# A change to a kernel

A Trainium2 kernel in raw Bass. Each change is traced through the code before it is run; then its result is given, and at the end why.

## The inputs

The reference program's inputs, by name, type and shape:

~~~text
L0_attn_a_x: float32 [4, 512, 128]
L0_attn_a_in_proj_w: float32 [256, 128]
L0_attn_a_conv_w: float32 [128, 8]
L0_attn_a_conv_b: float32 [128]
L0_attn_a_x_proj_w: float32 [40, 128]
L0_attn_a_dt_proj_w: float32 [128, 8]
L0_attn_a_dt_proj_b: float32 [128]
L0_attn_a_A_log: float32 [128, 16]
L0_attn_a_D_param: float32 [128]
L0_attn_a_out_proj_w: float32 [128, 128]
L0_attn_a_ln1_g: float32 [128]
L0_attn_a_ln1_b: float32 [128]
L0_attn_a_ln2_g: float32 [128]
L0_attn_a_ln2_b: float32 [128]
L0_attn_a_w1: float32 [512, 128]
L0_attn_a_b1: float32 [512]
L0_attn_a_w2: float32 [128, 512]
L0_attn_a_b2: float32 [128]
L0_attn_b_ln1_g: float32 [128]
L0_attn_b_ln1_b: float32 [128]
L0_attn_b_Wqkv: float32 [128, 384]
L0_attn_b_bqkv: float32 [384]
L0_attn_b_Wo: float32 [128, 128]
L0_attn_b_bo: float32 [128]
L0_attn_b_ln2_g: float32 [128]
L0_attn_b_ln2_b: float32 [128]
L0_attn_b_W1: float32 [128, 512]
L0_attn_b_b1: float32 [512]
L0_attn_b_W2: float32 [512, 128]
L0_attn_b_b2: float32 [128]
L0_ffn_gate_w: float32 [128, 24]
L0_ffn_gate_b: float32 [24]
L0_ffn_w1: float32 [24, 128, 512]
L0_ffn_b1: float32 [24, 512]
L0_ffn_w2: float32 [24, 512, 128]
L0_ffn_b2: float32 [24, 128]
~~~

## The kernel

This version passes the check below. Parts that the changes do not touch are left out, as marked.

~~~python
from contextlib import ExitStack
import numpy as np
import concourse.bass as bass
from concourse import mybir
P = 128
D = 128
NB = 4
T = 512
TT = T // P
NT = NB * TT
NS = 16
NCONV = 8
# ... lines 13 to 32 left out
LEAD = 4
# ... lines 34 to 40 left out
AX_X = mybir.AxisListType.X
class Core:
    def __init__(self, nc, ctx, io, out):
        self.nc, self.ctx, self.io, self.out = nc, ctx, io, out
        self.bank = ctx.enter_context(nc.psum_tensor("bank", [P, 8, T], F32))
        self.X = self.sb("X", [P, NT, D])
        self.rows0 = self.sb("rows0", [P, NT, ROW])
        self.XN = self.rows0[:, :, 0:D]
        self.UN = self.sb("UN", [P, NT, D])
        self.ident = self.sb("ident", [P, P])
        self.identb = self.sb("identb", [P, P], BF16)
        self.half = self.sb("half", [P, NT])
# ... lines 53 to 57 left out
        self.results = nc.dram_tensor("results", ((TOPK * NT + SLOT_TILES) * P, D), F32).ap()
        self.consts_in = self.sem("consts_in")
        self.work = self.sb("work", [P, 2 * NB, T])
        self.gate = self.sb("gate", [P, TOPK, NT])
# ... lines 62 to 70 left out
    def sem(self, name, ctx=None):
        return (ctx or self.ctx).enter_context(self.nc.semaphore(name))
    def tiles(self, k):
        return self.bank[:, k, :].rearrange("p (t n) -> p t n", n=P)
class Stage:
    def __init__(self, core, tag):
        self.core, self.tag, self.ctx = core, tag, ExitStack()
# ... lines 78 to 80 left out
    def sem(self, name):
        s = self.core.sem(f"{self.tag}_{name}", self.ctx)
        self.sems.append(s)
        return s
# ... lines 85 to 88 left out
    def part(self, tag):
# ... lines 90 to 106 left out
        self.st, self.tag = st, tag
    def sb(self, name, shape, dt=F32):
        return self.st.sb(f"{self.tag}_{name}", shape, dt)
    def sem(self, name):
        return self.st.sem(f"{self.tag}_{name}")
    def lead(self, name):
        return self.st.lead(f"{self.tag}_{name}")
class Norm:
    def __init__(self, st, name, of=None):
        self.again = of is not None
        self.stats = of.stats if of else st.sb(name + "_stats", [P, NT, 6])
        self.mv = of.mv if of else st.sb(name + "_mv", [P, NT, 2])
        self.ve = st.sb(name + "_ve", [P, NT])
        self.rs = st.sb(name + "_rs", [P, NT])
        self.negmean = st.sb(name + "_negmean", [P, NT])
        self.shift = st.sb(name + "_shift", [P, NT])
# ... lines 123 to 127 left out
        self.normed = st.sem(name + "_normed")
# ... lines 129 to 137 left out
def norm_apply(v, ln, src, dst, b):
    v.wait_ge(ln.mean_var_ready, b * TT + TT)
    v.wait_ge(ln.rstd_ready, b + 1)
    for i in range(b * TT, b * TT + TT):
        v.tensor_scalar(dst[:, i, :], src[:, i, :], ln.mv[:, i, 0:1], ln.rs[:, i:i + 1],
                        ALU.subtract, ALU.mult).then_inc(ln.normed, 1)
def norm_scalar(act, ln, src, dst, b):
    act.wait_ge(ln.shift_ready, b + 1)
    for i in range(b * TT, b * TT + TT):
        act.activation(dst[:, i, :], src[:, i, :], ACT.Identity, bias=ln.shift[:, i:i + 1],
                       scale=ln.rs[:, i:i + 1]).then_inc(ln.normed, 1)
# ... lines 149 to 162 left out
def combine(v, core, added, b, layer):
    tiles = range(b * TT, b * TT + TT)
    v.wait_ge(core.back_in[b], 16 * TOPK * layer)
    for k in range(TOPK):
        if k:
            v.wait_ge(added[0], b * TT + TT)
        for i in tiles:
            v.scalar_tensor_tensor(out=core.X[:, i, :], in0=core.back[k][:, i, :], scalar=core.gate[:, k, i:i + 1],
                                   in1=core.X[:, i, :], op0=ALU.mult, op1=ALU.add).then_inc(added[k], 1)
class Experts:
    def __init__(self, core, st, layer, ln_in, room):
        self.core, self.layer, self.ln_in = core, layer, ln_in
        st = self.st = st.part(f"e{layer}")
        sb, sem, lead = st.sb, st.sem, st.lead
# ... lines 177 to 181 left out
        self.numbers = sb("numbers", [P, TOPK, NT])
# ... lines 183 to 186 left out
        self.expert = sb("expert", [P, NT, TOPK])
        self.joined = sb("joined", [P, 2, NE])
        self.carry = sb("carry", [P, NB + 1, NE], BF16)
        self.slotf, self.slot = sb("slotf", [P, NT, TOPK]), sb("slot", [P, NT, TOPK], U32)
# ... lines 191 to 197 left out
        self.gdiff, self.gexp, self.gsum = (sb(n, [P, NT]) for n in ("gdiff", "gexp", "gsum"))
# ... lines 199 to 206 left out
        self.score, self.best, self.best_at = scratch(NT, NE), scratch(NT, 8), scratch(NT, 8, dt=U32)
# ... lines 208 to 260 left out
    def sync(self, sp):
        e, core = self, self.core
        sp.wait_ge(core.sent, 16 * TOPK * NT * e.layer)
# ... lines 264 to 275 left out
        for b in range(NB):
            for k in range(TOPK):
                sp.dma_start(core.back[k][:, b * TT:b * TT + TT, :],
                             results[:, k * NT + b * TT:k * NT + b * TT + TT, :]).then_inc(core.back_in[b], 16)
        if e.layer == 2:
            for b in range(NB):
                sp.wait_ge(e.added[1], b * TT + TT)
                sp.dma_start(core.out[b].rearrange("(t p) d -> p t d", p=P), core.X[:, b * TT:b * TT + TT, :])\
                    .then_inc(e.stored, 16)
            sp.wait_ge(e.stored, 16 * NB)
    def send(self, g, b, k):
# ... lines 287 to 291 left out
        if k == 0:
            g.wait_ge(e.ln_in.normed, b * TT + TT)
# ... lines 294 to 299 left out
        e, core = self, self.core
# ... lines 301 to 305 left out
    def copy(self, act, b):
# ... lines 307 to 309 left out
        act.activation(e.xT[:, b % 2, :], e.core.bank[:, e.T_BANK, :], ACT.Identity).then_inc(e.xT_ready, 1)
        act.activation(e.rows1[:, b * TT:b * TT + TT, 0:D], e.core.XN[:, b * TT:b * TT + TT, :],
                       ACT.Identity).then_inc(e.rows1_ready, 1)
    def scalar(self, act):
        e, core = self, self.core
# ... lines 315 to 376 left out
    def vector(self, v):
        e, core, X, XF = self, self.core, self.core.X, self.core.XN
# ... lines 379 to 388 left out
        v.tensor_tensor(e.tile_start[:], e.tile_end[:], e.ntile[:], ALU.subtract).then_inc(e.route_end, 1)
# ... lines 390 to 393 left out
        v.scalar_tensor_tensor(out=e.begun[:], in0=e.tile_start[:], scalar=number, in1=e.terms[:, 0, :],
                               op0=ALU.is_le, op1=ALU.subtract).then_inc(e.route_end, 1)
# ... lines 396 to 409 left out
        v.tensor_tensor(e.gdiff[:], e.best[:, :, 1], e.best[:, :, 0], ALU.subtract).then_inc(e.gdiff_ready, 1)
# ... lines 411 to 416 left out
        for j in range(SLOT_TILES + 3):
# ... lines 418 to 441 left out
            if 0 <= j - SKIP_AT < NT:
                v.tensor_tensor(X[:, j - SKIP_AT, :], X[:, j - SKIP_AT, :], XF[:, j - SKIP_AT, :], ALU.add)\
                    .then_inc(e.skip_added, 1)
        v.wait_ge(e.gate_step, 3)
        v.wait_ge(e.skip_added, NT)
# ... lines 447 to 450 left out
    def turn(self, pe, b):
        e, core = self, self.core
# ... lines 453 to 455 left out
        pe.wait_ge(e.ln_in.normed, b * TT + TT)
# ... lines 457 to 461 left out
        e, core = self, self.core
# ... lines 463 to 484 left out
        e, core = self, self.core
# ... lines 486 to 520 left out
def mamba(core, st):
    nc, io, bank, X = core.nc, core.io, core.bank, core.X
# ... lines 523 to 541 left out
    spare = core.UN[:].rearrange("p t d -> p (t d)")
# ... lines 543 to 547 left out
    sz_rows1, bc_xT, dx_tiles = st.sb("sz_rows1", [P, NT * ROW]), st.sb("bc_xT", [P, 2 * T]), st.sb("dx_tiles", [P, AHEAD * ROW + 2 * FB * P])
# ... lines 549 to 553 left out
    UN, UT = token_major(work[:, 0:NB, :]), work[:, NB:2 * NB, :]
    EXPV, RELU = work[:, 0:NB, :], work[:, NB:2 * NB, :]
    hc = core.UN[:].rearrange("p (b t) d -> p b (t d)", t=TT)
# ... lines 557 to 573 left out
    ln_x, ln_1, ln_2, ln_next = (Norm(st, n) for n in ("ln_x", "ln_1", "ln_2", "ln_next"))
# ... lines 575 to 587 left out
    with nc.Block() as block:
        W_LOADS = 12
        @block.sync
        def _(sp):
            for b in range(NB):
                sp.dma_start(X[:, b * TT:b * TT + TT, :], io["x"][b].rearrange("(t p) d -> p t d", p=P)).then_inc(x_in[b], 16)
# ... lines 594 to 627 left out
        def _(g):
# ... lines 629 to 632 left out
            for ln in (ln_x, ln_1):
                for b in range(NB):
                    norm_pool(g, core, ln, b)
            g.wait_ge(ln_x.normed, NT)
            g.wait_ge(w_in, 16 * W_LOADS)
            g.tensor_tensor(X[:], X[:], b2[:].unsqueeze(1).to_broadcast([P, NT, D]), ALU.add).then_inc(b2_added, 1)
# ... lines 639 to 651 left out
            for b in range(NB):
                g.tensor_tensor(X[:, b * TT:b * TT + TT, :], X[:, b * TT:b * TT + TT, :],
# ... lines 654 to 667 left out
        def _(act):
            st.set_leads(act)
            for b in range(NB):
                norm_scalar(act, ln_x, X, X1, b)
# ... lines 672 to 674 left out
            def turned(b):
                act.wait_ge(un_turned, b + 1)
                act.activation(UT[:, b, :], bank[:, b, :], ACT.Identity, bias=vec[:, LN1B:LN1B + 1],
                               scale=vec[:, LN1G:LN1G + 1]).then_inc(uT_ready, 1)
            def projected(b):
# ... lines 680 to 682 left out
                act.activation(xpad[:, NCONV - 1:], bank[:, 4, :], ACT.Identity).then_inc(xpad_ready, 1)
# ... lines 684 to 714 left out
            for k in range(NB * NS):
# ... lines 716 to 718 left out
                if on_pool(k + 2):
                    act.wait_ge(b_ready, LEAD + k + 3)
                    act.activation(dbx[3], bank[:, 4 + k % 2, :], ACT.Identity).then_inc(b_copied, 1)
                act.wait_ge(c_ready, LEAD + k + 1)
                act.wait_ge(hc_ready, LEAD + k - 1)
                act.activation(c_sb[:, k % 2, :], bank[:, 6 + k % 2, :], ACT.Identity).then_inc(c_copied, 1)
            def turned_xa(b):
                act.wait_ge(xa_turned, LEAD + b + 1)
                act.activation(UT2[:, b, :], bank[:, b, :], ACT.Identity, bias=vec[:, LN2B:LN2B + 1],
                               scale=vec[:, LN2G:LN2G + 1]).then_inc(xaT_ready, 1)
            act.wait_ge(proj_ready, NB)
            norm_scalar(act, ln_2, XA, UN2, 0)
            for b in range(1, NB):
                norm_scalar(act, ln_2, XA, UN2, b)
# ... lines 733 to 749 left out
        def _(v):
            for b in range(NB):
                v.wait_ge(x_in[b], 16)
                norm_stats(v, ln_x, X, b)
# ... lines 754 to 758 left out
            for b in range(NB):
                v.wait_ge(ln_x.normed, b * TT + TT)
                norm_stats(v, ln_1, X1, b)
                if b >= 1:
                    norm_apply(v, ln_1, X1, UN, b - 1)
            norm_apply(v, ln_1, X1, UN, NB - 1)
            def split(b):
# ... lines 766 to 770 left out
                v.tensor_tensor(rest[:], bank[0:96, 3, :], BC[:, b, :], ALU.subtract).then_inc(split_step, 1)
# ... lines 772 to 775 left out
                v.tensor_tensor(BC[64:96, b, :], rest[64:96, :], mid[64:96, :], ALU.subtract).then_inc(bc_split, 1)
# ... lines 777 to 789 left out
            v.scalar_tensor_tensor(out=EXPV, in0=DX[:], scalar=1.0, in1=EXPV,
                                   op0=ALU.subtract, op1=ALU.subtract).then_inc(delta_step, 1)
            v.wait_ge(delta_step, 1)
            v.wait_ge(relu_ready, LEAD + NB)
            v.tensor_tensor(RELU, RELU, EXPV, ALU.subtract).then_inc(delta_step, 1)
# ... lines 795 to 834 left out
            def finish(b):
                v.wait_ge(ffn_ready, LEAD + b + 1)
                v.tensor_tensor(X[:, b * TT:b * TT + TT, :], X[:, b * TT:b * TT + TT, :], core.tiles(b % 2),
                                ALU.add).then_inc(x_done, 1)
                v.wait_ge(x_done, LEAD + b + 1)
                norm_stats(v, ln_next, X, b)
            for b in range(NB):
# ... lines 842 to 844 left out
                norm_apply(v, ln_next, X, core.XN, b)
# ... lines 846 to 851 left out
        def _(pe):
            pe.wait_ge(w_in, 16 * W_LOADS)
            pe.wait_ge(core.consts_in, 16)
            def turn(b):
                pe.wait_ge(ln_1.normed, b * TT + TT)
                for t in range(TT):
                    tr = pe.transpose(core.tiles(b)[:, t, :], UN[:, b * TT + t, :], core.ident[:])
# ... lines 859 to 936 left out
            def turn_xa(b):
                pe.wait_ge(ln_2.normed, b * TT + TT)
# ... lines 939 to 971 left out
            e.grade(pe, 1)
            feed_forward(3, 1)
            e.rank(pe, 1)
            for b in range(2, NB):
                e.turn(pe, b)
                e.grade(pe, b)
                e.rank(pe, b)
            e.tensor(pe)
def attention(core, st):
    nc, io, bank, X = core.nc, core.io, core.bank, core.X
    UNITS = NB * NH // 4
    ROWS = 6 * HD
    Q_PARTS = ((0, 0, 0), (1, 1), (2,))
    K_PARTS = ((0, 1, 2), (0, 1), (0,))
    PLACED = len(Q_PARTS)
    SCALE = 1.0 / float(np.sqrt(HD))
    ROT = (7, 0)
    stacks = nc.dram_tensor("stacks", (2, NB, NH, ROWS, T), BF16).ap()
    vec = st.sb("vec", [P, 6])
    LN1G, LN1B, LN2G, LN2B, BQ, BK = range(6)
    wqkv = st.sb("wqkv", [P, 3 * D])
    bv = st.sb("bv", [P, D])
    rot = st.sb("rot", [P, P])
    turn_odd = st.sb("turn_odd", [P, 2, T])
    cos, sin = turn_odd[:, 0, :], turn_odd[:, 1, :]
    wo = st.sb("wo", [P, D])
    bo, b2 = st.sb("bo", [P, D]), st.sb("b2", [P, D])
    w1, b1 = st.sb("w1", [P, FF]), st.sb("b1", [P, FB])
    w2 = st.sb("w2", [P, FB, D])
    hide = st.sb("hide", [P, 2, 2, P], BF16)
    XB = core.XN
    v_tiles = st.sb("v_tiles", [P, AHEAD * ROW + 2 * FB * P])
    V = v_tiles[:, 0:NT * D].rearrange("p (t d) -> p t d", d=D)
    A = st.sb("A", [P, NT, D])
    turned = st.sb("turned", [P, 2, T])
    uT = [turned[:, p, :] for p in range(2)]
    front = st.sb("front", [P, 5 * T])
    qk = front[:, 3 * T:].rearrange("p (x n) -> p x n", n=T)
    tabs = st.sb("tabs", [P, NE * D])
    hT = [core.work[:, NB * p:NB * p + NB, :] for p in range(2)]
    ropes = A[:].rearrange("p (b t) d -> p b (t d)", t=TT)
    side, turnedqk = ([x[:, 2 * i:2 * i + 2, :] for x in (ropes, hT[1])] for i in range(2))
    va = [tabs[:, (4 + p) * T:(5 + p) * T].rearrange("p (t h c) -> p t h c", h=4, c=32) for p in range(2)]
    peak = [st.sb(f"peak{p}", [P, TT, 2, 2]) for p in range(2)]
    shift = [st.sb(f"shift{p}", [P, TT, 2, 64], BF16) for p in range(2)]
    low = [turned[:, 1, p * T // 2:(p + 1) * T // 2].bitcast(BF16) for p in range(2)]
    low_turned = bank[:, 6, 0:T // 2].bitcast(BF16)
    spread = st.sb("spread", [P, 4, P], BF16)
    UN = core.UN
    un_halves = UN[:].rearrange("p t d -> p (t d)").rearrange("p (k a n) -> p k a n", k=2, a=2)
    prob = [un_halves[:, 0], un_halves[:, 1], hT[1][:, 0:2, :], hT[1][:, 2:4, :], turn_odd[:]]
    token_major = lambda x: x.rearrange("p b (t d) -> p (b t) d", d=D)
    oT = turned[:, 0, :]
    rsum = st.sb("rsum", [P, TT, 4])
    aT = uT
    XA = V
    spaces = [tabs[:, 0:4 * T].bitcast(BF16).rearrange("p (s n) -> p s n", n=T), hT[0][:].rearrange("p f n -> p (f n)").bitcast(BF16)
              .rearrange("p (s n) -> p s n", n=T)]
    QS, KS = ([spaces[q // 2][:, 4 * (q % 2) + 2 * x:4 * (q % 2) + 2 * x + 2, :] for q in range(4)] for x in range(2))
    parts = [front[:, 0:3 * T].bitcast(BF16).rearrange("p (i n) -> p i n", n=T), hT[0][:].rearrange("p f n -> p (f n)").bitcast(BF16)
             .rearrange("p (i n) -> p i n", n=T)]
    part = [[[parts[p][:, 3 * x + i, :] for i in range(3)] for x in range(2)] for p in range(2)]
    qkv_in, rope_in, w_in = st.sem("qkv_in"), st.sem("rope_in"), st.sem("w_in")
    low_set, va_set = st.sem("low_set"), st.sem("va_set")
    ln_0, ln_2, ln_next = (Norm(st, n) for n in ("ln_0", "ln_2", "ln_next"))
    ln_1 = Norm(st, "ln_1", of=ln_0)
    added = [st.sem("first_added"), st.sem("second_added")]
    un_turned, uT_ready, q_ready, k_ready = map(st.lead, ("un_turned", "uT_ready", "q_ready", "k_ready"))
    qk_ready, rot_ready, v_ready, v_kept = map(st.lead, ("qk_ready", "rot_ready", "v_ready", "v_kept"))
    cos_ready, sin_ready, rope_ready = map(st.lead, ("cos_ready", "sin_ready", "rope_ready"))
    part_ready = [st.sem(f"part_ready{x}") for x in range(2)]
    part_out = [[st.sem(f"part_out{x}_{p}") for p in range(2)] for x in range(2)]
    unit_in = [st.sem(f"unit_in{q}") for q in range(4)]
    va_ready = st.lead("va_ready")
    peak_scored, peak_read = st.lead("peak_scored"), st.lead("peak_read")
    scored, exp_ready = map(st.lead, ("scored", "exp_ready"))
    shift_hi, shift_ready = st.lead("shift_hi"), st.lead("shift_ready")
    shift_turned, low_ready = st.lead("shift_turned"), st.lead("low_ready")
    av_done = [st.lead(f"av_done{n}") for n in range(3)]
    oT_ready, oT_turned, rsum_ready, a_ready = map(st.lead, ("oT_ready", "oT_turned", "rsum_ready", "a_ready"))
# ... lines 1052 to 1058 stand in the diff
    ACROSS, FIRST, LAST = (0, 1), 2, 4
    group = lambda a, n=ROWS: slice(64 * a, 64 * a + n)
    scores_of = lambda q, k: FIRST + 2 * ((q + k) % 2)
    def sweep(eng, prepare, step):
        prepare()
        for q in range(4):
            step(q, 0, q, 2, first=(q == 0))
        with eng.Fori(1, UNITS // 4 - 1) as i:
            for q in range(4):
                step(i * 4 + q, i, q, 2)
        for q in range(4):
            step(UNITS - 4 + q, UNITS // 4 - 1, q, min(2, 3 - q))
    def after(i, q, n):
        return i + (q + n) // 4, (q + n) % 4
    W_LOADS = 8
    UT = A[:].rearrange("p (b t) d -> p b (t d)", t=TT)
    plain = A[:].rearrange("p t d -> p (t d)")
    spare = UN[:].rearrange("p t d -> p (t d)")
    room = dict(scratch=spare, w1b=spare, rows1=front[:, 0:NT * ROW], xT=turn_odd[:].rearrange("p a n -> p (a n)"), b2all=tabs[:],
                xs=v_tiles[:, 0:AHEAD * ROW], hid=v_tiles[:, AHEAD * ROW:], ysb=plain[:, 0:4 * D], xsT=plain[:, 4 * D:6 * D])
    e = Experts(core, st, 2, ln_next, room)
    with nc.Block() as block:
        @block.sync
        def _(sp):
            for dst, name in ((vec, "vec_b"), (wqkv, "wqkv")):
                sp.dma_start(dst[:], io[name]).then_inc(qkv_in, 16)
            sp.dma_start(bv[:], io["bv"].partition_broadcast(P)).then_inc(qkv_in, 16)
            for dst, name in ((rot, "rot"), (cos, "cos"), (sin, "sin")):
                sp.dma_start(dst[:], io[name]).then_inc(rope_in, 16)
            for dst, name in ((hide, "hide"), (spread, "spread"),
                              (wo, "wo"), (w1, "b_w1"), (b1, "b_b1_t")):
                sp.dma_start(dst[:], io[name]).then_inc(w_in, 16)
            for dst, name in ((bo, "bo"), (b2, "b_b2")):
                sp.dma_start(dst[:], io[name].partition_broadcast(P)).then_inc(w_in, 16)
            sp.dma_start(w2[:], io["b_w2"].rearrange("(f p) n -> p f n", p=P)).then_inc(w_in, 16)
            e.load_tables(sp)
            placed = stacks.rearrange("x b h (d r) n -> x (b h d) r n", d=HD)
            def keep(b, p):
                for x, runs in ((0, Q_PARTS), (1, K_PARTS)):
                    sp.wait_ge(part_ready[x], b + 1)
                    r = 0
                    for run in runs:
                        n, i = len(run), 3 * x + run[0]
                        src = parts[p][:, i:i + n, :] if run[0] < run[-1] else parts[p][:, i, :].unsqueeze(1).to_broadcast([P, n, T])
                        sp.dma_start(placed[x, b * P:b * P + P, r:r + n, :], src).then_inc(part_out[x][p], 16)
                        r += n
            flat = stacks.rearrange("x b h r n -> x (b h) r n")
            def load(u, q):
                for x, S in ((0, QS), (1, KS)):
                    src = flat[x, bass.ds(u * 4, 4)].rearrange("(a s) r n -> a r s n", a=2)
                    for a in range(2):
                        sp.dma_start(S[q][64 * a:64 * a + ROWS, :, :], src[a]).then_inc(unit_in[q], 16)
            keep(0, 0)
            keep(1, 1)
            for x in range(2):
                sp.wait_ge(part_out[x][0], 16 * PLACED)
            load(0, 0)
            keep(2, 0)
            load(1, 1)
            keep(3, 1)
            for x in range(2):
                for p in range(2):
                    sp.wait_ge(part_out[x][p], 16 * PLACED * 2)
            load(2, 2)
            load(3, 3)
            with sp.Fori(0, UNITS // 4 - 1) as i:
                for q in range(4):
                    u = i * 4 + q
                    sp.wait_ge(scored, LEAD + STEPS * u + STEPS)
                    load(u + 4, q)
            sp.wait_ge(proj_ready, 1)
            e.load_bias(sp)
            e.sync(sp)
        @block.gpsimd
        def _(g):
            def times_cos(b):
                g.wait_ge(qk_ready, LEAD + 2 * b + 2)
                if b == 1:
                    g.wait_ge(added[1], NT)
                for x in range(2):
                    g.wait_ge(rope_ready, LEAD + 2 * b + x - 3)
                    g.tensor_tensor(side[b % 2][:, x, :], qk[:, x, :], cos[:], ALU.mult).then_inc(cos_ready, 1)
            norm_pool(g, core, ln_1, 0)
            norm_pool(g, core, ln_1, 1)
            norm_pool(g, core, ln_1, 2)
            g.wait_ge(rope_in, 16 * 3)
            times_cos(0)
            norm_pool(g, core, ln_1, 3)
            times_cos(1)
            norm_pool(g, core, ln_0, 0)
            norm_pool(g, core, ln_0, 1)
            times_cos(2)
            norm_pool(g, core, ln_0, 2)
            norm_pool(g, core, ln_0, 3)
            times_cos(3)
            for p in range(2):
                g.memset(shift[p][:], 0.0).then_inc(low_set, 1)
                g.memset(va[p][:], 0.0).then_inc(va_set, 1)
            g.wait_ge(va_set, 2)
            for p in range(2):
                g.memset(va[p][:, :, :, HD:HD + 1], 1.0).then_inc(va_set, 1)
            g.wait_ge(va_set, 4)
            g.wait_ge(v_kept, LEAD + NB)
            def values(u, p):
                tile0, col0 = u // 4 * TT, u % 4 * 32
                apart(g, core)
                g.tensor_copy(va[p][:, :, :, 0:HD],
                              V[:, bass.ds(tile0, TT), bass.ds(col0, 32)].rearrange("p t (h d) -> p t h d", d=HD))\
                    .then_inc(va_ready, 1)
            def add_bias(b):
                for B, bias in ((XB, bo), (X, b2)):
                    t = slice(b * TT, b * TT + TT)
                    g.tensor_tensor(B[:, t, :], B[:, t, :], bias[:].unsqueeze(1).to_broadcast([P, TT, D]), ALU.add)\
                        .then_inc(bias_added, 1)
# ... lines 1173 to 1178 stand in the diff
                g.wait_ge(av_done[2], LEAD + u + 1)
                values(u + 2, p)
            for u in range(NB):
                step(u, u % 2, bias=u)
            with g.Fori(2, UNITS // 2 - 1) as i:
                for p in range(2):
                    step(i * 2 + p, p)
            for b in range(NB):
                norm_pool(g, core, ln_2, b)
            g.wait_ge(bias_added, 2 * NB)
            for b in range(NB):
                g.tensor_tensor(X[:, b * TT:b * TT + TT, :], X[:, b * TT:b * TT + TT, :],
                                XA[:, b * TT:b * TT + TT, :], ALU.add).then_inc(xa_added, 1)
            norm_pool(g, core, ln_next, 0)
            norm_pool(g, core, ln_next, 1)
            e.send(g, 0, 0)
            norm_pool(g, core, ln_next, 2)
            e.send(g, 0, 1)
            e.send(g, 1, 0)
            norm_pool(g, core, ln_next, 3)
            e.send(g, 1, 1)
            for b in range(2, NB):
                for k in range(TOPK):
                    e.send(g, b, k)
            e.gpsimd(g)
        @block.scalar
        def _(act):
            st.set_leads(act)
            def keep_uT(b):
                act.wait_ge(un_turned, LEAD + b + 1)
                act.wait_ge(v_ready, LEAD + b - 1)
                act.activation(uT[b % 2][:], bank[:, b, :], ACT.Identity, bias=vec[:, LN1B:LN1B + 1],
                               scale=vec[:, LN1G:LN1G + 1]).then_inc(uT_ready, 1)
            def keep_qk(b):
                for x in range(2):
                    act.wait_ge((q_ready, k_ready)[x], LEAD + b + 1)
                    act.wait_ge(cos_ready, LEAD + 2 * b + x - 1)
# ... lines 1216 to 1251 stand in the diff
                act.activation(low[p][:], low_turned, ACT.Identity).then_inc(low_ready, 1)
            def keep_output(u):
                act.wait_ge(av_done[2], LEAD + u + 1)
                act.wait_ge(oT_turned, LEAD + u)
                act.activation(oT[:], bank[:, 7, :], ACT.Identity).then_inc(oT_ready, 1)
            def prepare():
                keep_shift(0, 0)
            def step(u, i, q, more, first=False):
                for k in range(STEPS):
                    act.wait_ge(scored, LEAD + STEPS * u + k + 1)
                    act.wait_ge(av_done[k // 2], LEAD + u)
                    f = scores_of(q, k)
                    act.activation(prob[k], bank[:, f:f + 2, :], ACT.Exp, scale=SCALE).then_inc(exp_ready, 1)
                    if k == 1 and not first:
                        keep_output(u - 1)
                if more:
                    keep_shift(u + 1, 1 - q % 2)
            sweep(act, prepare, step)
            keep_output(UNITS - 1)
            act.preload_act_table(ACT.Gelu)
            act.wait_ge(w_in, 16 * W_LOADS)
            for b in range(NB):
                act.wait_ge(at_turned, b + 1)
                if b >= 2:
                    act.wait_ge(proj_ready, b - 1)
                act.activation(aT[b % 2][:], bank[:, b, :], ACT.Identity).then_inc(aT_ready, 1)
            act.wait_ge(proj_ready, NB)
            def turned_xa(b):
                act.wait_ge(xa_turned, LEAD + b + 1)
                act.activation(UT[:, b, :], bank[:, b, :], ACT.Identity, bias=vec[:, LN2B:LN2B + 1],
                               scale=vec[:, LN2G:LN2G + 1]).then_inc(xaT_ready, 1)
            act.wait_ge(a_ready, LEAD + UNITS)
            norm_scalar(act, ln_2, XA, UN, 0)
            for b in range(1, NB):
                norm_scalar(act, ln_2, XA, UN, b)
                turned_xa(b - 1)
            def bend(b):
                act.wait_ge(ffn_ready, LEAD + b - 1)
                for f in range(FB):
                    act.wait_ge(h1_ready, LEAD + FB * b + f + 1)
                    act.activation(hT[b % 2][:, f, :], bank[:, 4 + f, :], ACT.Gelu,
                                   bias=b1[:, f:f + 1]).then_inc(h1_gelu, 1)
            bend(0)
            turned_xa(NB - 1)
            bend(1)
            bend(2)
            e.copy(act, 0)
            bend(3)
            for b in range(1, NB):
                e.copy(act, b)
            e.scalar(act)
        @block.vector
        def _(v):
            def join(b):
                combine(v, core, added, b, 1)
                v.wait_ge(added[1], b * TT + TT)
                norm_stats(v, ln_0, X, b)
            def times_sin(b):
                v.wait_ge(v_ready, LEAD + b + 1)
                v.tensor_tensor(V[:, b * TT:b * TT + TT, :], core.tiles(6),
                                bv[:].unsqueeze(1).to_broadcast([P, TT, D]), ALU.add).then_inc(v_kept, 1)
                for x in range(2):
                    v.wait_ge(rot_ready, LEAD + 2 * b + x + 1)
                    if b >= 2:
                        v.wait_ge(part_ready[x], b - 1)
                    v.tensor_tensor(turnedqk[b % 2][:, x, :], core.bank[:, ROT[x], :], sin[:], ALU.mult).then_inc(sin_ready, 1)
            def rotate(b):
                for x in range(2):
                    t, k = turnedqk[b % 2][:, x, :], 2 * b + x
# ... lines 1321 to 1333 stand in the diff
            v.wait_ge(rope_in, 16 * 3)
            times_sin(0)
# ... lines 1336 to 1344 stand in the diff
                w = (qt + 1) * P
                for a in range(2):
                    v.wait_ge(peak_scored, LEAD + NP * u + 2 * n + a + 1)
                    v.tensor_reduce(peak[p][:, qt, a, ss[0]:ss[-1] + 1],
                                    bank[:, ACROSS[a], 0:len(ss) * w].rearrange("p (j n) -> p j n", n=w),
                                    AX_X, ALU.max).then_inc(peak_read, 1)
            def split_peaks(u, p):
                v.wait_ge(peak_read, LEAD + NP * u + NP)
                apart(v, core)
                v.tensor_scalar(shift[p][:, :, :, 0:2], peak[p][:], -1.0, None, ALU.mult).then_inc(shift_hi, 1)
                v.wait_ge(shift_hi, LEAD + u + 1)
                apart(v, core)
                v.scalar_tensor_tensor(out=shift[p][:, :, :, 32:34], in0=peak[p][:], scalar=-1.0,
                                       in1=shift[p][:, :, :, 0:2], op0=ALU.mult, op1=ALU.subtract).then_inc(shift_ready, 1)
            def prepare():
                for n in range(len(PEAKS)):
                    read_peaks(0, 0, n)
                split_peaks(0, 0)
                for n in range(len(PEAKS)):
                    read_peaks(1, 1, n)
            def normalise(u):
                v.wait_ge(oT_turned, LEAD + u + 1)
                o = core.tiles(6).rearrange("p t (h c) -> p t h c", c=32)
                v.reciprocal(rsum[:], o[:, :, :, HD]).then_inc(rsum_ready, 1)
                v.wait_ge(rsum_ready, LEAD + u + 1)
                apart(v, core)
                v.tensor_tensor(A[:, bass.ds(u // 4 * TT, TT), bass.ds(u % 4 * 32, 32)]
                                .rearrange("p t (h d) -> p t h d", d=HD), o[:, :, :, 0:HD],
                                rsum[:].unsqueeze(3).to_broadcast([P, TT, 4, HD]), ALU.mult).then_inc(a_ready, 1)
            def step(u, i, q, more, first=False):
                p = q % 2
                if more > 1:
                    read_peaks(u + 2, p, 0)
                if more:
                    split_peaks(u + 1, 1 - p)
                if more > 1:
                    for n in range(1, 4):
                        read_peaks(u + 2, p, n)
                if not first:
                    normalise(u - 1)
                if more > 1:
                    for n in range(4, len(PEAKS)):
                        read_peaks(u + 2, p, n)
            sweep(v, prepare, step)
            normalise(UNITS - 1)
            e.number_rows(v)
            v.wait_ge(bias_added, 2 * NB)
            for b in range(NB):
                v.wait_ge(proj_ready, b + 1)
                v.tensor_tensor(XA[:, b * TT:b * TT + TT, :], core.tiles(4 + b), XB[:, b * TT:b * TT + TT, :],
                                ALU.add).then_inc(xa_ready, 1)
                v.wait_ge(xa_ready, b + 1)
                norm_stats(v, ln_2, XA, b)
            v.wait_ge(xa_added, NB)
            def finish(b):
                v.wait_ge(ffn_ready, LEAD + b + 1)
                v.tensor_tensor(X[:, b * TT:b * TT + TT, :], X[:, b * TT:b * TT + TT, :], core.tiles(b % 2),
                                ALU.add).then_inc(x_done, 1)
                v.wait_ge(x_done, LEAD + b + 1)
                norm_stats(v, ln_next, X, b)
            for b in range(NB):
                finish(b)
                if b >= 1:
                    e.choose(v, b - 1)
                norm_apply(v, ln_next, X, core.XN, b)
                if b >= 1:
                    e.locate(v, b - 1)
            e.choose(v, NB - 1)
            e.locate(v, NB - 1)
            e.vector(v)
        @block.tensor
        def _(pe):
            def turn_un(b):
                pe.wait_ge(ln_1.normed, b * TT + TT)
                for t in range(TT):
                    tr = pe.transpose(core.tiles(b)[:, t, :], UN[:, b * TT + t, :], core.ident[:])
                tr.then_inc(un_turned, 1)
            turn_un(0)
            for b in range(NB):
                pe.wait_ge(uT_ready, LEAD + b + 1)
# ... lines 1425 to 1565 left out
            def turn_xa(b):
                pe.wait_ge(ln_2.normed, b * TT + TT)
                for t in range(TT):
                    tr = pe.transpose(core.tiles(b)[:, t, :], UN[:, b * TT + t, :], core.ident[:])
# ... lines 1570 to 1610 left out
        core = Core(nc, ctx, io, out)
        st = Stage(core, "m")
# ... lines 1613 to 1615 left out
        st = Stage(core, "t")
        with st.ctx:
            attention(core, st)
def constants():
# ... lines 1620 to 1635 left out
    return dict(cos=np.cos(angle), sin=np.sin(angle), rot=np.kron(np.eye(NH, dtype=np.float32), swap),
# ... lines 1637 to 1641 left out
                numbers=(P * np.arange(TOPK * NT)[None, :] + np.arange(P)[:, None]).astype(np.float32),
                partition=np.arange(P, dtype=np.float32)[:, None],
                spare=(P * (TOPK * NT + np.arange(SLOT_TILES))[None, :] + np.arange(P)[:, None]).astype(np.float32),
# ... lines 1645 to 1663 left out
def kernel(**inputs):
# ... lines 1665 to 1668 left out
    io = {k: nc.dram_tensor(f"in_{k}", v.shape, mybir.dt.from_np(v.dtype), kind="ExternalInput").ap()
# ... lines 1670 to 1674 left out
~~~

## The check

Each version is built for the chip and then run in the instruction-level simulator with its race detector on. The run must end, and the outputs must be finite and agree with the reference within bounds. A version can fail by a data race, a semaphore race, a deadlock, NaN or inf, wrong values, a read of memory that it has not written, or a refusal by the build. The simulator fills memory that was never written with NaN and refuses most reads of bytes that still belong to an earlier tile. The race detector takes semaphore waits and drains, with what follows from them, as order. Queue order serves between TensorE's matmuls and transposes, except in the row-tile case below; on another engine it does not order a compute instruction's write after an earlier compute instruction's read, whatever the distance. It also counts as data races, when nothing orders them, two engines on one PSUM bank and 32-partition quadrant, reads included; two matmuls from different row tiles of one tiling mode into one bank and quadrant; and two Pool instructions in which different Q7 cores both read or both write the same 16 partitions, the cores being counted from each operand's start partition. A wait on an engine's compute instruction covers its earlier compute instructions. Most reads of SBUF or PSUM bytes last written under another tensor's name are refused, padding included.

## Change 1, to the kernel above

~~~diff
--- before.py
+++ after.py
@@ -1052,7 +1052,7 @@
     at_turned, aT_ready, proj_ready, xa_ready, xa_added = map(st.sem, ("at_turned", "aT_ready", "proj_ready", "xa_ready", "xa_added"))
     xa_turned, xaT_ready, h1_ready, h1_gelu = map(st.lead, ("xa_turned", "xaT_ready", "h1_ready", "h1_gelu"))
     ffn_ready, x_done, bias_added = st.lead("ffn_ready"), st.lead("x_done"), st.sem("bias_added")
-    part_copied, rest_ready = st.sem("part_copied"), st.sem("rest_ready")
+    part_copied, rest_ready = [st.sem(f"part_copied{n}") for n in range(2)], st.sem("rest_ready")
     PEAKS = [(3, (0,)), (3, (1,)), (2, (0,)), (2, (1,)), (1, (0, 1)), (0, (0, 1))]
     NP = 2 * len(PEAKS)
     STEPS = 5
@@ -1173,6 +1173,7 @@
             values(0, 0)
             values(1, 1)
             g.wait_ge(w_in, 16 * W_LOADS)
+            g.wait_ge(ln_0.normed, NT)
             def step(u, p, bias=None):
                 if bias is not None:
                     add_bias(bias)
@@ -1216,36 +1217,36 @@
                     act.wait_ge(rot_ready, LEAD + 2 * b + x - 1)
                     act.activation(qk[:, x, :], bank[:, 4 + x, :], ACT.Identity,
                                    bias=vec[:, BQ + x:BQ + x + 1]).then_inc(qk_ready, 1)
-            def keep_parts(b):
+            def keep_parts(b, n):
                 for x in range(2):
                     k = 2 * b + x
-                    act.wait_ge(rope_ready, LEAD + k + 1)
-                    if b >= 2:
-                        act.wait_ge(part_out[x][b % 2], 16 * PLACED)
-                    act.activation(part[b % 2][x][0], turnedqk[b % 2][:, x, :], ACT.Identity).then_inc(part_copied, 1)
-                    act.wait_ge(rest_ready, k + 1)
-                    act.activation(part[b % 2][x][1], turnedqk[b % 2][:, x, :], ACT.Identity).then_inc(part_copied, 1)
+                    if n == 0:
+                        act.wait_ge(rope_ready, LEAD + k + 1)
+                        if b >= 2:
+                            act.wait_ge(part_out[x][b % 2], 16 * PLACED)
+                    else:
+                        act.wait_ge(rest_ready, k + 1)
+                    act.activation(part[b % 2][x][n], turnedqk[b % 2][:, x, :], ACT.Identity).then_inc(part_copied[n], 1)
             norm_scalar(act, ln_1, X, UN, 0)
-            norm_scalar(act, ln_1, X, UN, 1)
             act.wait_ge(qkv_in, 16 * 3)
             keep_uT(0)
+            norm_scalar(act, ln_1, X, UN, 1)
             keep_qk(0)
             norm_scalar(act, ln_1, X, UN, 2)
             keep_uT(1)
             keep_qk(1)
+            keep_parts(0, 0)
             norm_scalar(act, ln_1, X, UN, 3)
-            keep_parts(0)
-            keep_uT(2)
-            keep_qk(2)
-            keep_parts(1)
-            norm_scalar(act, ln_0, X, XB, 0)
-            keep_uT(3)
-            keep_qk(3)
-            norm_scalar(act, ln_0, X, XB, 1)
-            keep_parts(2)
-            norm_scalar(act, ln_0, X, XB, 2)
-            keep_parts(3)
-            norm_scalar(act, ln_0, X, XB, 3)
+            keep_parts(0, 1)
+            for b in range(2, NB):
+                keep_uT(b)
+                keep_qk(b)
+                keep_parts(b - 1, 0)
+                keep_parts(b - 1, 1)
+            keep_parts(NB - 1, 0)
+            keep_parts(NB - 1, 1)
+            for b in range(NB):
+                norm_scalar(act, ln_0, X, XB, b)
             act.preload_act_table(ACT.Exp)
             def keep_shift(u, p):
                 act.wait_ge(shift_turned, LEAD + u + 1)
@@ -1321,13 +1322,16 @@
                     v.wait_ge(sin_ready, LEAD + k + 1)
                     v.wait_ge(cos_ready, LEAD + k + 1)
                     v.tensor_tensor(t, t, side[b % 2][:, x, :], ALU.add).then_inc(rope_ready, 1)
-            def take_apart(b):
+            def take_first(b):
                 for x in range(2):
-                    t, k = turnedqk[b % 2][:, x, :], 2 * b + x
-                    v.wait_ge(part_copied, 2 * k + 1)
+                    t = turnedqk[b % 2][:, x, :]
+                    v.wait_ge(part_copied[0], 2 * b + x + 1)
                     v.tensor_tensor(t, t, part[b % 2][x][0], ALU.subtract).then_inc(rest_ready, 1)
-                    v.wait_ge(part_copied, 2 * k + 2)
-                    v.tensor_tensor(part[b % 2][x][2], t, part[b % 2][x][1], ALU.subtract).then_inc(part_ready[x], 1)
+            def take_second(b):
+                for x in range(2):
+                    v.wait_ge(part_copied[1], 2 * b + x + 1)
+                    v.tensor_tensor(part[b % 2][x][2], turnedqk[b % 2][:, x, :], part[b % 2][x][1],
+                                    ALU.subtract).then_inc(part_ready[x], 1)
             for b in range(NB):
                 join(b)
             v.wait_ge(qkv_in, 16 * 3)
@@ -1336,9 +1340,11 @@
             rotate(0)
             for b in range(1, NB):
                 times_sin(b)
-                take_apart(b - 1)
+                take_first(b - 1)
                 rotate(b)
-            take_apart(NB - 1)
+                take_second(b - 1)
+            take_first(NB - 1)
+            take_second(NB - 1)
             v.wait_ge(low_set, 2)
             def read_peaks(u, p, n):
                 qt, ss = PEAKS[n]
~~~

### Trace

1. Hunks in order.
 - `part_copied` becomes two semaphores, one per part number.
 - Pool gains `g.wait_ge(ln_0.normed, NT)` before its unit steps.
 - ACT's `keep_parts(b)` becomes `keep_parts(b, n)`. `norm_scalar(ln_1, .., 1)` moves behind `keep_uT(0)`, `keep_parts(0, 0)` comes before ln_1 group 3, and ln_0 groups 0 to 2 (X to XB) move behind the last parts, where group 3 already stood.
 - Vector's `take_apart` splits into `take_first` and `take_second`.
 - Vector's loop puts `take_second(b - 1)` behind `rotate(b)`.
 - Buffers touched: `turnedqk[0/1]`, `part[0/1][x][0..2]`, UN, X and XB. No shape or PSUM bank changes.

2. Semaphore counts, first trip b=0. ACT `keep_parts(0,0)` waits `rope_ready` LEAD+1 and LEAD+2, copies `part[0][x][0]`, and raises `part_copied[0]` to 1, 2. Vector `take_first(0)` waits `2*b+x+1` = 1, 2 and raises `rest_ready` to 1, 2. `keep_parts(0,1)` waits `k+1` = 1, 2 and raises `part_copied[1]` to 1, 2. `take_second(0)` waits 1, 2 and raises `part_ready[x]` to 1. For b=3 the values are 7, 8 on the three shared counters and 4 on `part_ready[x]`. Each counter has one incrementing engine and runs in x order, so no foreign increment meets a wait.

3. Is the in-place subtraction `t = t - part0` ordered against ACT's two reads of t? The first read completes before `part_copied[0]`, which `take_first` awaits. The second read starts after `rest_ready`. `take_second` reads the same t after `part_copied[1]`, which itself follows `rest_ready`, so the vector write-then-read of t passes through a semaphore. The Trainium skill warns that the vector engine's own pipeline flush does not make such a read safe; here a wait stands between.

4. Can `times_sin(b)` overwrite `turnedqk[b%2]` too early? At b=2 it targets `turnedqk[0]` and waits `part_ready[x] >= 1`, which comes from `take_second(0)`. That now sits behind `rotate(1)` but still ahead of `times_sin(2)` in the vector queue, so it is already issued. `take_second(0)` awaited ACT's second copy, so all of block 0's readers are finished. At b=3 the value is 2, from `take_second(1)` behind `rotate(2)`. `rotate(b)` touches only the other half of `turnedqk`, so the late `take_second(b-1)` does not meet it.

5. Reuse of `part[b%2]`. For b=2, `keep_parts(2,0)` waits `part_out[x][0] >= 48`, which is three DMAs of 16. The n=1 call has no such wait, but it follows both n=0 waits on the same engine, x=0 and x=1. The DMAs waited `part_ready[x]`, so `take_first(0)` and `take_second(0)`, which read parts 0 and 1, are covered too. `take_second(2)` writes part 2 after `part_copied[1]`, hence after the DMA read. `keep(2,0)` cannot add to `part_out` before `part_ready` 3, which needs ACT past that wait, so 48 has only one origin.

6. Do the DMAs see all three parts? `keep(b, p)` waits `part_ready[x] >= b+1`. `take_second(b)`, x, awaited `part_copied[1]` = 2b+x+1, and a wait on ACT's instruction covers ACT's earlier ones, the n=0 copy included.

7. Deadlock, start. `keep_uT(0)` waits `un_turned` LEAD+1, which needs only `turn_un(0)` and group 0. PE's printed order is `turn_un(0)`, then the loop's wait on `uT_ready`, so delaying group 1 behind `keep_uT(0)` blocks nothing there. Group 1 precedes `keep_qk(0)` as before.

8. Does `keep_parts(0,0)` ahead of ln_1 group 3 form a cycle? It needs `rotate(0)`, thus `cos_ready`, `sin_ready`, `rot_ready` and `v_ready` of block 0. In the passing order, `keep_qk(1)` waits `rot_ready` LEAD+1 and LEAD+2 before group 3, so PE issues block 0's rotations without `turn_un(3)`. Pool's `times_cos(0)` needs only `qk_ready` LEAD+2. The place of v(0) in PE's loop is left out; `keep_qk(1)`, also ahead of group 3, already needs block 1's projections. `norm_pool(ln_1, 3)` lies behind `times_cos(0)` only, so shift data for group 3 arrives.

9. Deadlock, middle. `keep_parts(0,1)` needs `take_first(0)`, behind `times_sin(1)`: block 1's v and rotations, whose inputs `keep_uT(1)` and `keep_qk(1)` precede on ACT. `rotate(1)` needs `times_cos(1)`, which waits `qk_ready` LEAD+4, already issued. For b=2, `keep_qk(2)` precedes `keep_parts(1,0)`; `rotate(2)` needs `times_cos(2)`, fed by `qk_ready` LEAD+6, also already issued. `keep_parts(1,1)` needs `take_first(1)`, ahead of `rotate(2)`. The tail, b=3, waits on sync's `keep(1,1)` for `part_out[x][1]`, which follows `take_second(1)`. No back edge appears.

10. ln_0 now runs last on ACT. Who reads XB or writes X before it ends? Pool's `add_bias(b)` changes both XB and X. Formerly `times_cos(3)`'s `qk_ready` covered group 0, and the `av_done` waits covered the rest. Now group 0 comes after `keep_qk(3)`, which would expose `add_bias(0)`. The added wait on 16 covers all four groups (4 × 4 increments), both the reads of X and the writes of XB. Pool's `norm_pool(ln_0, 0..3)` and `times_cos(3)` all precede that wait, so ACT can reach the count. Vector's later read of XB waits `bias_added`.

11. Could ACT's Exp overwrite `turnedqk` while `take_second(3)` reads it? `prob[2]` and `prob[3]` are `hT[1]`, the same bytes, and unit 0 loads after block 0 and 1 stores only. ACT first runs `keep_shift(0, 0)`, which waits `shift_turned`, fed by the shift that vector's `split_peaks(0, 0)` makes behind `take_second(3)`. The PE link between them is left out, but that chain held the old `take_apart(3)` at the same place, and `take_second` stays ahead of `prepare`.

12. Operands: all are fp32 or bf16 SBUF tiles on ACT and Vector as before. One semaphore is added; the total in use cannot be formed from the printed lines.

13. Weighing: the riskiest new access is `add_bias(0)` on XB and X against the delayed ln_0 normalisation, closed by `g.wait_ge(ln_0.normed, NT)`. The split of parts is closed by the two `part_copied` counters and `rest_ready`. What stays unprinted is the PE order. The forecast is that the version passes.

Verdict before the run: it passes the check (chance of passing: 88 in 100).

### Result

The version passed the check.

## Why change 1 passed

A near version failed with a data race:

~~~text
RaceCondition: Single-core race (core 0)
READ(X) without proper synchronization with prior op WRITE(X) which is Pool instruction #295, but this READ is only synchronized with Pool instructions through #285.
Prior Instruction I-9837 :  PL TensorTensor out=[dt.float32@X_set:[[2048, 128], [1, 512]]] in=[dt.float32@X_set:[[2048, 128], [1, 512]], dt.float32@t_b2_set:[[128, 128], [0, 4], [1, 128]]] op=AluOpType.add  update:S[t_bias_added]++1
[cut]
~~~

From that version to this one:

~~~diff
--- before.py
+++ after.py
@@ -1174,4 +1174,5 @@
             values(1, 1)
             g.wait_ge(w_in, 16 * W_LOADS)
+            g.wait_ge(ln_0.normed, NT)
             def step(u, p, bias=None):
                 if bias is not None:
~~~

The change moves `norm_scalar(act, ln_0, X, XB, b)` for blocks 0 to 2 behind `keep_parts(NB - 1, 1)`, where block 3 already stood. These activations read X and write XB. Pool's `add_bias(b)` rewrites both in place: `for B, bias in ((XB, bo), (X, b2))`. In the old order, ln_0 group 0 stood before `keep_qk(3)`, whose `qk_ready` increments Pool awaits in `times_cos(3)`; that covered group 0. Now every group follows `keep_qk(3)`, so that wait covers none of them.

The added `g.wait_ge(ln_0.normed, NT)` closes this: four groups of four increments make 16, so all reads of X and writes of XB are complete before `add_bias(0)`.

The near version lacks only that line. Its message names a Pool `TensorTensor` on X with `t_b2_set`, raising `t_bias_added`, which is the X half of an `add_bias`; a READ of X is ordered only through an earlier Pool instruction. The reader is cut off; likely it is an ln_0 `norm_scalar` activation on ACT. The rule, from the check, is that a read and a write on two engines need a semaphore path between them.

On a chip. No chip run of this version is shown, and a pass in the simulator leaves that open.

The trace in hindsight. The forecast was right. Step 10 decided it: it found the lost cover of `qk_ready` and the 16 increments behind the new wait. One detail in step 11 is false: by the line that defines `side` and `turnedqk`, `turnedqk[1]` is `hT[1][:, 2:4, :]`, so only `prob[3]` shares its bytes, while `prob[2]` lies over `side[1]` and `turnedqk[0]` lies in A; the step's conclusion does not depend on it. Steps 8 and 11 leaned on left-out PE lines: where block 0's v stands, and how `shift_turned` follows the vector's shift. The pass settles for the simulator the doubts about deadlock and about Exp writing `prob[3]` over `turnedqk[1]`. The semaphore total in step 12, left open there, was accepted by the build.

To carry over. When reads or writes of a buffer are moved later on one engine, find each other engine that rewrites that buffer in place, and check that a semaphore wait there still covers the moved instructions; a wait on an increment they used to precede no longer does.
